# A change to a kernel

A Trainium2 kernel in raw Bass for eight cores. Each change is traced through the code before it is run; then its result is given, and at the end why.

## The inputs

From the reference program:

~~~python
kernel_name = 'mk_early_fusion_embed_d2_tok_img1024_r4_cbd2b0'
~~~

The reference program's inputs, by name, type and shape, before any split over the cores:

~~~text
x: float32 [4, 3, 224, 224]
x_txt: int32 [4, 512]
mask_BS_i1_0: int32 [4, 512]
L0_tok_weight: float32 [256, 768]
L0_tok_class_token: float32 [1, 1, 256]
L0_tok_pos_embedding: float32 [1, 1, 256]
L0_txt_emb: float32 [28, 256]
L0_txt_pca_lookup: float32 [28, 20]
L0_txt_proj_w: float32 [20, 256]
L0_txt_proj_b: float32 [256]
L0_txt_fus_w: float32 [512, 256]
L0_txt_fus_b: float32 [256]
L0_txt_ln_g: float32 [256]
L0_txt_ln_b: float32 [256]
L0_attn_Wqkv: float32 [256, 768]
L0_attn_Wproj: float32 [256, 256]
L0_attn_lambda_q1: float32 [128]
L0_attn_lambda_k1: float32 [128]
L0_attn_lambda_q2: float32 [128]
L0_attn_lambda_k2: float32 [128]
L0_ffn_w_gate: float32 [1024, 256]
L0_ffn_w_up: float32 [1024, 256]
L0_ffn_w_down: float32 [256, 1024]
L1_attn_Wq: float32 [16, 256, 64]
L1_attn_bq: float32 [16, 64]
L1_attn_Wk: float32 [16, 256, 64]
L1_attn_bk: float32 [16, 64]
L1_attn_Wv: float32 [16, 256, 64]
L1_attn_bv: float32 [16, 64]
L1_attn_Wc: float32 [1024, 256]
L1_attn_bc: float32 [256]
L1_ffn_norm1_w: float32 [256]
L1_ffn_w1: float32 [1024, 256]
L1_ffn_act_scale: float32 [1]
L1_ffn_act_bias: float32 [1]
L1_ffn_norm2_w: float32 [1024]
L1_ffn_w2: float32 [256, 1024]
~~~

## The kernel

This version passes the check below. Parts that the changes do not touch are left out, as marked.

~~~python
from contextlib import ExitStack
import concourse.bass as bass
from concourse import mybir
F32 = mybir.dt.float32
BF16 = mybir.dt.bfloat16
F32R = mybir.dt.float32r
I32 = mybir.dt.int32
ALU = mybir.AluOpType
ACT = mybir.ActivationFunctionType
AX = mybir.AxisListType
P = 128
NCORES = 8
# ... lines 13 to 20 left out
T = 1 + NPATCH + TXT
NT = -(-T // P)
# ... lines 23 to 37 left out
class Kernel:
    def __init__(self, nc, args, out, ctx):
        self.nc, self.a, self.out, self.ctx = nc, args, out, ctx
# ... lines 41 to 44 left out
        self.ident = self.sb(ctx, "ident", [P, P], BF16)
# ... lines 46 to 63 left out
    def sb(self, ctx, name, shape, dt):
        return ctx.enter_context(self.nc.sbuf_tensor(self.stage + name, shape, dt))
    def ps(self, ctx, name, shape, dt):
        return ctx.enter_context(self.nc.psum_tensor(self.stage + name, shape, dt))
    def sem(self, ctx, name):
        made = ctx.enter_context(self.nc.semaphore(self.stage + name))
        self.sems.append(made.num)
        return made
    def place_attn1(self):
        ctx, self.stage = self.ctx, "all_"
# ... lines 74 to 79 left out
    def place_parts(self):
        ctx, self.stage = self.ctx, "all_"
        self.wq_parts, self.wk_parts = [[self.sb(ctx, f"{w}_{n}", [P, 2, DC, 2, DK], F32) for n in PARTS] for w in ("wq", "wk")]
# ... lines 83 to 99 left out
                 (self.wc[:, :, :], a["L1_attn_Wc"].rearrange("(m p) n -> p m n", p=P))]
        for w, n in ((self.wq, "L1_attn_Wq"), (self.wk, "L1_attn_Wk"), (self.wv, "L1_attn_Wv")):
            for c in range(DC):
                loads.append((w[:, c, :, :], a[n][:, c * P:(c + 1) * P, :].rearrange("h p d -> p h d")))
        columns = [(self.slot_col[:, :], a["slot_positions"].rearrange("two p -> p two")),
                   (self.bq[:, :], a["L1_attn_bq"].rearrange("(m two) d -> (two d) m", two=2)),
                   (self.bk[:, :], a["L1_attn_bk"].rearrange("(m two) d -> (two d) m", two=2))]
        for dst, src in loads:
            sp.dma_start(dst, src).then_inc(self.s_attn1, 16)
        for dst, src in columns:
            sp.dma_start(dst, src, allow_slow_non_contiguous=True).then_inc(self.s_attn1, 16)
        sp.wait_ge(self.s_attn1, 16 * (len(loads) + len(columns)))
    def clear_semaphores(self):
        low, high = min(self.sems), max(self.sems) + 1
        assert len(set(self.sems)) == high - low
        with self.nc.Block() as block:
            @block.gpsimd
            def _(pool):
                pool.sem_clear(range(low, high))
WEIGHTS = ["L0_tok_weight", "L0_ffn_w_gate", "L0_ffn_w_up", "L0_ffn_w_down", "L1_ffn_w1", "L1_ffn_w2"]
TOK, GATE, UP, DOWN, W1, W2 = range(6)
FFN_WEIGHTS = (GATE, UP, DOWN, W1, W2)
PX_BLOCK = 3 * PATCH
class RawHeads:
    def __init__(self, k, ctx):
        k.stage = "raw_"
        self.raw = k.sb(ctx, "raw", [P, GROUPS, NT, 6, HD], F32)
        self.lam = k.sb(ctx, "lam", [P, 4, 128], F32)
        self.s_raw = [k.sem(ctx, f"loaded{g}") for g in range(GROUPS)]
        self.s_lam = k.sem(ctx, "lam_loaded")
        self.s_stored = k.sem(ctx, "projections_stored")
# ... lines 131 to 137 stand in the diff
    def load_group(self, sp, g):
        q_rows, k_rows, v_rows = self.rows
        for r in range(QH):
            at = g * QH * T + r * T
            sp.dma_start(self.raw[:, g, :, r, :], q_rows[at:at + TP, :].rearrange("(c p) d -> p c d", p=P)).then_inc(self.s_raw[g], 16)
        for n, rows in ((4, k_rows), (5, v_rows)):
            sp.dma_start(self.raw[:, g, :, n, :], rows[g * T:g * T + TP, :].rearrange("(c p) d -> p c d", p=P)).then_inc(self.s_raw[g], 16)
    def constants(self, pool):
        causal_mask(pool, self.mask, self.s_mask)
        pool.memset(self.zero[:, :], 0.0).then_inc(self.s_init, 1)
        pool.memset(self.stack[:, :, :, 4, 96:98], 1.0).then_inc(self.s_init, 1)
        pool.wait_ge(self.s_init, 2)
    def split(self, eng, g, step):
        s, n = g % 2, 4 * g
        eng.wait_ge(self.s_raw[g], 96)
        zeros = lambda n: self.zero[:, :].unsqueeze(2).unsqueeze(3).to_broadcast([P, NT, n, HD])
        x = self.raw[:, g, :, 0:5, :]
        t1, t2 = [self.rest[:, i, :, :, :] for i in range(2)]
        part = lambda r, i: self.stack[:, s, :, r, i * HD:(i + 1) * HD]
        q, kk, both = slice(0, 4), slice(4, 5), slice(0, 5)
        eng.tensor_tensor(part(both, 0), x, zeros(5), ALU.add).then_inc(step, 1)
        eng.wait_ge(step, n + 1)
        eng.tensor_tensor(t1, x, part(both, 0), ALU.subtract).then_inc(step, 1)
        eng.wait_ge(step, n + 2)
        eng.tensor_tensor(part(both, 3), t1, zeros(5), ALU.add).then_inc(step, 1)
        eng.wait_ge(step, n + 3)
        eng.tensor_tensor(t2, t1, part(both, 3), ALU.subtract).then_inc(step, 1)
        eng.wait_ge(step, n + 4)
        eng.tensor_tensor(part(q, 1), part(q, 0), zeros(4), ALU.add)
        eng.tensor_copy(part(q, 4), part(q, 0))
        eng.tensor_copy(part(q, 2), part(q, 3))
        eng.tensor_copy(part(q, 5), t2[:, :, q, :])
        eng.tensor_copy(part(kk, 2), part(kk, 0))
        eng.tensor_copy(part(kk, 5), part(kk, 0))
        eng.tensor_copy(part(kk, 1), part(kk, 3))
        eng.tensor_copy(part(kk, 4), t2[:, :, kk, :]).then_inc(self.s_split, 1)
def tiles_read(g):
    return min(TILES, -(-(T * (g + 1) + TP - T) * HD // 128 // P))
class Front:
    def __init__(self, k, heads, ctx):
        k.stage = "front_"
        rows = [k.a[n].shape[0] // P for n in WEIGHTS]
        cols = [k.a[n].shape[1] for n in WEIGHTS]
        self.rows, self.cols = rows, cols
        self.x = k.sb(ctx, "x", [P, HALF * PATCH], F32)
        self.w = [k.sb(ctx, f"w{i}", [P, rows[i], cols[i]], F32) for i in range(6)]
        self.tern = [k.sb(ctx, f"tern{i}", [P, rows[i], cols[i] + (P // 2 - PX_BLOCK if i == TOK else 0)], BF16) for i in range(6)]
# ... lines 185 to 195 left out
def stage_embed(k, front):
# ... lines 197 to 200 left out
    with ExitStack() as ctx:
        sb = lambda n, s, t=F32: k.sb(ctx, n, s, t)
        ps = lambda n, s, t=F32: k.ps(ctx, n, s, t)
        sem = lambda n: k.sem(ctx, n)
# ... lines 205 to 218 left out
        tab1, tab2 = [[sb(f"{n}_{part}", [VOC, D]) for part in PARTS] for n in ("tab1", "tab2")]
# ... lines 220 to 253 left out
        tok_jobs = [[(base, 4 * g + px, c, px * D + c * P) for px in range(4) for c in range(2) for base in (0, 64)] for g in range(4)]
        N_TXT, N_SMALL = 4, 2
        with nc.Block() as block:
            @block.sync
            def _(sp):
# ... lines 259 to 283 left out
                for t in range(2):
                    sp.wait_ge(s_eo, t + 1)
                    first = 1 + t * HALF
                    for r0, r1 in ((first, min(first + HALF, P)), (P, first + HALF)):
                        if r0 < r1:
                            at = r0 % P
                            sp.dma_start(k.h[at:at + r1 - r0, r0 // P, :], emb_out[r0 - first:r1 - first, t, :]).then_inc(s_h, 16)
# ... lines 291 to 293 left out
            def _(pool):
                pool.memset(k.ident[:, :], 0.0).then_inc(s_zero, 1)
                pool.memset(k.identf[:, :], 0.0).then_inc(s_zero, 1)
                pool.wait_ge(s_zero, 2)
                for m in (k.ident, k.identf):
                    pool.affine_select(out=m[:, :], in_=m[:, :], compare_op=ALU.not_equal, fill=1.0,
                                       base=0, pattern=[[-1, P]], channel_multiplier=1).then_inc(s_id, 1)
# ... lines 301 to 305 left out
                pool.iota(io_i[:, :], pattern=[[0, 1]], base=0, channel_multiplier=1).then_inc(s_tx, 1)
# ... lines 307 to 316 left out
                pool.tensor_tensor(mk[:, :], moh[:, 0:TXT], moh[:, 1:TXT + 1], ALU.add).then_inc(s_tx, 1)
                pool.wait_ge(s_tx, 9)
                pool.tensor_tensor(one_pass(win[:, :]), mk[:, :], moh[:, 2:TXT + 2], ALU.add).then_inc(s_win, 1)
            @block.scalar
            def _(act):
# ... lines 322 to 368 left out
            def _(dve):
# ... lines 370 to 375 left out
                dve.tensor_reduce(front.asum[:, TOK:TOK + 1], w[TOK][:, :, :].rearrange("p c n -> p (c n)"), AX.X, ALU.add,
                                  apply_absolute_value=True).then_inc(s_abs, 1)
                dve.wait_ge(s_x, 16 * 6)
                dve.tensor_reduce(mx[:, :], x[:, :].rearrange("p (t c) -> p t c", c=PATCH), AX.X, ALU.max,
# ... lines 380 to 383 left out
                dve.tensor_reduce(ss[:, :], y[:, :].rearrange("p (t c) -> p t c", c=PATCH), AX.X, ALU.add).then_inc(s_red, 1)
                dve.wait_ge(s_mag, 1)
                dve.tensor_scalar(w[TOK][:, :, :], w[TOK][:, :, :], -MAGIC, 1.0, ALU.add, ALU.min).then_inc(s_min, 1)
                dve.wait_ge(s_trm, 1)
                rows = lambda m: ps_st[0:HALF, m * P:(m + 1) * P].rearrange("p (b r) -> p b r", b=2)[:, :, 0:PX_BLOCK]
                dve.tensor_reduce(ssT, rows(1), AX.X, ALU.add).then_inc(s_tk, 1)
                dve.tensor_reduce(mxT, rows(0), AX.X, ALU.max).then_inc(s_tk, 1)
# ... lines 391 to 413 left out
                dve.tensor_scalar(xq[:, :], y[:, :], MAGIC, -MAGIC, ALU.add, ALU.add).then_inc(s_q, 1)
                dve.wait_ge(s_pos, 32)
                dve.tensor_tensor(clsp[:, :], cls[:, :], pos[0:1, :], ALU.add).then_inc(s_cls, 1)
# ... lines 417 to 421 left out
                for t in range(NX):
                    dve.wait_ge(s_own, t + 1)
                    dve.scalar_tensor_tensor(out=fused[:, t, :], in0=ps_o[:, t % 2, D:2 * D], scalar=rlen[:, t:t + 1],
                                             in1=fused[:, t, :], op0=ALU.mult, op1=ALU.add).then_inc(s_fu, 1)
# ... lines 426 to 437 left out
                for t in range(NX):
                    dve.wait_ge(s_nrm, t + 1)
                    dve.scalar_tensor_tensor(out=fused[:, t, :], in0=fused[:, t, :], scalar=rstd[:, t:t + 1], in1=lnb[:, :],
                                             op0=ALU.mult, op1=ALU.add).then_inc(s_bt, 1)
                for t in range(2):
                    dve.wait_ge(s_mm, t + 1)
                    dve.scalar_tensor_tensor(out=emb_out[0:HALF, t, :], in0=ps_half[t], scalar=dqw[0:HALF, t:t + 1],
                                             in1=pos[0:HALF, :], op0=ALU.mult, op1=ALU.add).then_inc(s_eo, 1)
                dve.wait_ge(front.s_w[FFN_WEIGHTS[-1]], 16)
                i = FFN_WEIGHTS[-1]
                dve.tensor_reduce(front.asum[:, i:i + 1], w[i][:, :, :].rearrange("p c n -> p (c n)"), AX.X, ALU.add, apply_absolute_value=True)
# ... lines 449 to 452 left out
            def _(pe):
# ... lines 454 to 476 left out
                def turn_tok(g):
                    if g >= 2:
                        pe.wait_ge(s_ev, g - 1)
                    for base, px, c, at in tok_jobs[g]:
                        last = pe.transpose(ps_t[base:base + P // 2, g % 2, at:at + P], tern[TOK][:, c, px * PX_BLOCK:px * PX_BLOCK + P // 2], k.ident[:, :])
# ... lines 482 to 500 left out
                for t in range(NX):
                    if t >= 2:
                        pe.wait_ge(s_fu, t - 1)
                    for words, tab, cols in ((oh, tab1, slice(0, D)), (win, tab2, slice(D, 2 * D))):
                        for n, part in enumerate(tab):
                            last = pe.matmul(ps_o[:, t % 2, cols], one_pass(words[:, P * t:P * (t + 1)]), one_pass(part[:, :]), start=(n == 0), stop=(n == 1))
# ... lines 507 to 512 left out
                    v = xq[64 * t:64 * t + PX_BLOCK, :].rearrange("p (t c) -> p t c", c=PATCH)
                    for px in range(PATCH):
                        last = pe.matmul(ps_half[t], v[:, :, px], tokT[64 * t:64 * t + PX_BLOCK, px, :],
                                         start=(px == 0), stop=(px == PATCH - 1))
                    last.then_inc(s_mm, 1)
def weight_unit(dve, k, front, which, ps_sum, s_tot, s_unit):
    lo, hi = which[0], which[-1] + 1
    dve.wait_ge(s_tot, 1)
    for i in which:
        dve.tensor_scalar(k.unit[:, i:i + 1], ps_sum[:, i:i + 1], 1.0 / (front.rows[i] * P * front.cols[i]), QEPS,
                          ALU.mult, ALU.max).then_inc(s_unit, 1)
    dve.wait_ge(s_unit, len(which))
    dve.reciprocal(front.scale[:, lo:hi], k.unit[:, lo:hi]).then_inc(s_unit, 1)
TEXT_TILE = -(-(1 + NPATCH) // P)
def norm_stats(dve, h, tiles, st6, mv, s_st, s_bn, known=None):
    todo = tiles if known is None else known
    for t in range(todo):
        dve.bn_stats(st6[:, t, :], h[:, t, :]).then_inc(s_bn, 1)
    dve.wait_ge(s_bn, todo)
    for t in range(tiles):
        dve.bn_aggr(mv[:, t, :], st6[:, t, :]).then_inc(s_st, 1)
def norm_root(act, k, tiles, mv, sd, s_st, s_sd):
    act.wait_ge(s_st, tiles)
    act.activation(sd[:, 0:tiles], mv[:, 0:tiles, 1], ACT.Sqrt, bias=k.epsc[:, 0:1]).then_inc(s_sd, 1)
def norm_recip(dve, tiles, sd, rstd, s_sd, s_rs):
    dve.wait_ge(s_sd, 1)
    dve.reciprocal(rstd[:, 0:tiles], sd[:, 0:tiles]).then_inc(s_rs, 1)
    dve.wait_ge(s_rs, 1)
GROUPS = 8
EARLY_TILES = 2
ST = 98
NG = GROUPS
# ... lines 545 to 557 stand in the diff
B_COLS = [sum(x[2] for x in t) for t in B_TILES]
B_AT = [sum(B_COLS[:n]) for n in range(len(B_TILES))]
PT_COLS = sum(B_COLS)
PIECES = sorted(((j, q, n, B_AT[u] + c) for u, t in enumerate(B_TILES) for j, q, n, c in t), key=lambda x: (x[1] >= 512, x[0]))
DIAGONAL = [n for n, (j, q, _, _) in enumerate(PIECES) if q == j * P]
# ... lines 563 to 572 stand in the diff
    k.stage = "qkv_"
    w, tern, heads = front.w, front.tern, front.heads
    with ExitStack() as ctx:
        sb = lambda n, s, t=F32: k.sb(ctx, n, s, t)
        sem = lambda n: k.sem(ctx, n)
        wqkv = front.wqkv
        mv, sd, rstd = sb("mv", [P, TILES, 2]), sb("sd", [P, TILES]), sb("rstd", [P, TILES])
        xn, xT, o = sb("xn", [P, TILES, D]), sb("xT", [P, 2, D]), sb("o", [P, TILES, 768])
        ps_x = k.ps(ctx, "ps_x", [P, 2, 512], F32)
        ps_q = k.ps(ctx, "ps_q", [P, 2, 512], F32)
        ps_kv = k.ps(ctx, "ps_kv", [P, 2, 512], F32)
        ps_w = k.ps(ctx, "ps_w", [P, 2, 1024], BF16)
        ps_sum = ps_kv[:, 1, 0:6]
        s_st, s_bn, s_sd, s_rs = sem("stats"), sem("bn"), sem("sd"), sem("rstd")
        s_xn, s_tr, s_xT, s_mm, s_oq, s_okv = sem("normed"), sem("turned"), sem("xT_ready"), sem("projected"), sem("q_out"), sem("kv_out")
        s_stored = heads.s_stored
        s_tot, s_unit, s_mag, s_min, s_tern = sem("totals_ready"), sem("unit_step"), sem("rounded"), sem("clipped_above"), sem("tern_ready")
        s_wt, s_wev = sem("weights_turned"), [sem(f"weights_out{i}") for i in range(2)]
        order = [GATE, UP, W1, DOWN, W2]
        jobs = []
        for i, dst in ((GATE, k.gateT), (UP, k.upT), (W1, k.w1T)):
            for kc in range(DC):
                jobs.append((i, [(c, kc, c * P) for c in range(FC)], dst[:, kc, :]))
        for i, dst in ((DOWN, k.downT), (W2, k.w2T)):
            for half in range(2):
                jobs.append((i, [(c, 4 * half + kc, kc * D + c * P) for kc in range(4) for c in range(DC)],
                             dst[:, 4 * half:4 * half + 4, :].rearrange("p a c -> p (a c)")))
        jobs_after = lambda t: range(2 * (t - 1), 2 * t) if t else range(0)
        with nc.Block() as block:
            @block.sync
            def _(sp):
                for t in range(TILES):
# ... lines 605 to 617 left out
            def _(pool):
# ... lines 619 to 621 left out
            def _(dve):
# ... lines 623 to 629 left out
                for t in range(TILES):
# ... lines 631 to 634 left out
                    if t < len(order):
                        dve.wait_ge(s_mag, t + 1)
                        dve.tensor_scalar(w[order[t]][:, :, :], w[order[t]][:, :, :], -MAGIC, 1.0, ALU.add, ALU.min).then_inc(s_min, 1)
# ... lines 638 to 643 left out
            def _(act):
# ... lines 645 to 670 left out
            def _(pe):
# ... lines 672 to 684 left out
                    if t >= 2:
                        pe.wait_ge(s_oq, t - 1)
                        pe.wait_ge(s_okv, t - 1)
                    for c in range(DC):
                        pe.matmul(ps_q[:, t % 2, :], xT[:, t % 2, c * P:(c + 1) * P], wqkv[:, c, 0:512], start=(c == 0), stop=(c == DC - 1))
                    for c in range(DC):
                        last = pe.matmul(ps_kv[:, t % 2, 0:256], xT[:, t % 2, c * P:(c + 1) * P], wqkv[:, c, 512:768], start=(c == 0), stop=(c == DC - 1))
                    last.then_inc(s_mm, 1)
                def turn_weights(n):
                    i, blocks, _ = jobs[n]
                    pe.wait_ge(s_tern, order.index(i) + 1)
                    if n >= 2:
                        pe.wait_ge(s_wev[n % 2], n // 2)
                    for row, col, at in blocks:
                        last = pe.transpose(ps_w[:, n % 2, at:at + P], tern[i][:, row, col * P:(col + 1) * P], k.ident[:, :])
                    last.then_inc(s_wt, 1)
                turn(0)
                for t in range(TILES):
                    if t + 1 < TILES:
                        turn(t + 1)
                    project(t)
                    for n in jobs_after(t):
                        turn_weights(n)
def stage_heads(k, front):
    nc, a = k.nc, k.a
    k.stage = "heads_"
    with ExitStack() as ctx:
        sb = lambda n, s, t=F32: k.sb(ctx, n, s, t)
        sem = lambda n: k.sem(ctx, n)
        raw = front.raw
        stack = front.stack
# ... lines 716 to 723 stand in the diff
        lam = front.lam
        lt = sb("lt", [P, 8])
        coef = sb("coef", [P, QH])
        zero, s_split = front.zero, front.s_split
        mask = front.mask
        psA = k.ps(ctx, "psA", [P, 3, 512], F32)
        psB = k.ps(ctx, "psB", [P, 2, 512], F32)
        psO = k.ps(ctx, "psO", [P, 2, 512], F32)
        psM = k.ps(ctx, "psM", [P, 512], F32)
        psQ = psMb = psM[:, :].bitcast(BF16)
        s_lt, s_le, s_coef = sem("lam_step"), sem("lam_exp"), sem("coef_ready")
# ... lines 735 to 741 stand in the diff
        with nc.Block() as block:
            @block.sync
            def _(sp):
                sp.wait_ge(front.s_stored, 48 * TILES)
                for g in range(GROUPS):
                    if tiles_read(g) > EARLY_TILES:
                        front.load_group(sp, g)
                k.load_attn1(sp)
            @block.gpsimd
            def _(pool):
                pool.wait_ge(front.s_stored, 48 * TILES)
                pool.memset(v[:, :, :, 16:17], 1.0).then_inc(s_init, 1)
                pool.memset(v[:, :, :, 17:32], 0.0).then_inc(s_init, 1)
                pool.memset(w[:, :, :, :, :], 0.0).then_inc(s_att, 4)
                def add_pairs(g, s):
                    for half, (c0, c1) in enumerate(((0, 4), (4, 6))):
                        pool.wait_ge(s_on, 2 * g + half + 1)
                        x = w[:, s, c0:c1, :, :].rearrange("p c (n two) d -> p c n two d", two=2)
                        pool.tensor_tensor(k.att[:, c0:c1, g * 32:(g + 1) * 32].rearrange("p c (n d) -> p c n d", n=2),
                                           x[:, :, :, 0, :], x[:, :, :, 1, :], ALU.add).then_inc(s_att, 1)
                front.split(pool, 1, front.s_step)
                pool.wait_ge(s_init, 2)
                def period(g):
                    s = g % 2
                    if 1 <= g <= NG:
                        pool.wait_ge(s_exp, 20 * g)
                        for piece in DIAGONAL:
                            _, _, cols, at = PIECES[piece]
                            block = e[:, 1 - s, :, at:at + min(P, cols)]
                            pool.affine_select(out=block, in_=block, compare_op=ALU.is_ge, fill=0.0, base=0,
                                               pattern=[[0, QH], [1, min(P, cols)]], channel_multiplier=-1).then_inc(s_sel, 1)
                    if g < NG:
# ... lines 774 to 776 left out
                        pool.tensor_tensor(v[:, s, :, 0:HD], raw[:, g, :, 5, :], zero[:, :].unsqueeze(2).to_broadcast([P, NT, HD]), ALU.add).then_inc(s_vc, 1)
# ... lines 778 to 783 left out
                    period(g)
            @block.scalar
            def _(act):
                def q_out(n, r):
                    act.wait_ge(s_Q, n + 1)
                    act.activation(qT[0:96, r, :], psQ[0:96, 0:TP], ACT.Copy).then_inc(s_qT, 1)
                def m_out(n, r):
                    act.wait_ge(s_M, n + 1)
                    act.activation(qT[96:98, r, 0:T + 1], psMb[96:98, 0:T + 1], ACT.Copy).then_inc(s_mT, 1)
                act.wait_ge(front.s_stored, 48 * TILES)
                for n in range(3):
                    q_out(n, n)
                m_out(0, 0)
                def period(g):
                    s = g % 2
                    if g >= 2:
                        act.wait_ge(s_pv, g - 1)
                    for r in range(QH):
                        n = 4 * g + r
                        if n == 3:
                            act.wait_ge(s_lt, 2)
                            act.activation(lt[:, 2:4], lt[:, 0:2], ACT.Exp).then_inc(s_le, 1)
                        for u in range(5):
                            act.wait_ge(s_B, 5 * n + u + 1)
                            act.activation(e[:, s, r, B_AT[u]:B_AT[u] + B_COLS[u]], psB[:, (r + u) % 2, 0:B_COLS[u]], ACT.Exp,
                                           scale=HD ** -0.5).then_inc(s_exp, 1)
                            if u == 1 and (n + 3 < 4 * NG):
                                q_out(n + 3, (r + 3) % 4)
                            if u == M_STEP - 1 and (n + 1 < 4 * NG):
                                m_out(n + 1, (r + 1) % 4)
                for g in range(NG):
                    period(g)
# ... lines 816 to 825 stand in the diff
                    dve.tensor_tensor(lv[:, :, 0, :], lv[:, :, 0, :], lv[:, :, 1, :], ALU.mult).then_inc(s_lt, 1)
                    dve.wait_ge(s_lt, 1)
                    dve.tensor_reduce(lt[:, 0:2], lv[:, :, 0, :], AX.X, ALU.add).then_inc(s_lt, 1)
                def lambda_factors():
                    dve.wait_ge(s_le, 1)
                    dve.tensor_tensor(lt[:, 4:5], lt[:, 2:3], lt[:, 3:4], ALU.subtract).then_inc(s_lt, 1)
                    dve.memset(coef[:, :], 1.0 - LAMBDA_INIT).then_inc(s_lt, 1)
                    dve.wait_ge(s_lt, 4)
                    dve.tensor_scalar(lt[:, 5:6], lt[:, 4:5], LAMBDA_INIT, -(1.0 - LAMBDA_INIT), ALU.add, ALU.mult).then_inc(s_lt, 1)
                    dve.wait_ge(s_lt, 5)
                    for r in (1, 3):
# ... lines 837 to 859 stand in the diff
                    if half == 0:
                        dve.wait_ge(s_pv, g + 1)
                    c0, c1 = ((0, 512), (512, T))[half]
                    dve.tensor_copy(oT[:, c0:c1], psO[:, half, 0:c1 - c0]).then_inc(s_oT, 1)
                def k_out(g, s):
                    dve.wait_ge(s_K, g + 1)
                    dve.tensor_copy(kT[:, s, :], psQ[0:ST, 0:TP]).then_inc(s_kT, 1)
                def o_out(g, s, half):
                    for c0, c1 in (((0, 4), (4, 6))[half],):
                        o = psM[:, 0:(c1 - c0) * P].rearrange("p (c r d) -> p c r d", r=QH, d=32)
                        dve.wait_ge(s_oturn, 2 * g + half + 1)
                        dve.reciprocal(rc[:, 0, c0:c1, :], o[:, :, :, 16]).then_inc(s_rc1, 1)
                        dve.wait_ge(s_rc1, 2 * g + half + 1)
                        dve.tensor_tensor(rc[:, 1, c0:c1, :], rc[:, 0, c0:c1, :],
                                          coef[:, :].unsqueeze(1).to_broadcast([P, c1 - c0, QH]), ALU.mult).then_inc(s_rc2, 1)
                        dve.wait_ge(s_rc2, 2 * g + half + 1)
                        dve.wait_ge(s_att, 2 * g + 2)
                        dve.tensor_tensor(w[:, s, c0:c1, :, :], o[:, :, :, 0:HD],
                                          rc[:, 1, c0:c1, :].unsqueeze(3).to_broadcast([P, c1 - c0, QH, HD]), ALU.mult).then_inc(s_on, 1)
                k_out(0, 0)
                maxima(0, 0, lambda u: None)
                maxima(1, 1, lambda u: negate(0, 0, u))
                def period(g):
                    s = g % 2
                    for r in range(QH):
                        n = 4 * g + r
                        def between(u):
                            if n + 1 < 4 * NG:
                                negate(n + 1, (r + 1) % 2, u)
                            if r == 0 and u in (2, 4) and (g >= 2):
                                o_copy(g - 2, u // 2 - 1)
# ... lines 891 to 899 left out
                        if n == 1:
                            lambda_sums()
                        if n == 4:
                            lambda_factors()
                for g in range(NG + 2):
                    period(g)
            @block.tensor
            def _(pe):
                def turn_k(g, s):
                    pe.wait_ge(s_split, g + 1)
                    for c in range(NT):
                        last = pe.transpose(psQ[0:ST, c * P:(c + 1) * P], stack[:, s, c, 4, :], k.ident[:, :])
                    last.then_inc(s_K, 1)
                def turn_q(r, s):
                    for c in range(NT):
                        last = pe.transpose(psQ[0:96, c * P:(c + 1) * P], stack[:, s, c, r, 0:96], k.ident[:, :])
                    last.then_inc(s_Q, 1)
                def turn_m(n, s):
                    pe.wait_ge(s_mS, n + 1)
                    for c in range(NT):
                        rows = Q_ROWS[c]
                        last = pe.transpose(psMb[96:98, Q_AT[c]:Q_AT[c] + rows], mS[0:rows, s, c, :], k.ident[0:rows, 0:rows])
                    last.then_inc(s_M, 1)
                def turn_o(g, half):
                    c0, c1 = ((0, 4), (4, 6))[half]
                    for c in range(c0, c1):
                        last = pe.transpose(psM[:, (c - c0) * P:(c - c0 + 1) * P], oT[:, c * P:(c + 1) * P], k.identf[:, :])
                    last.then_inc(s_oturn, 1)
                def a_tile(n, r, s, u):
                    if u == 0:
                        pe.wait_ge(s_qT, n + 1)
# ... lines 931 to 942 stand in the diff
                        pe.wait_ge(s_mT, n + 1)
                    if 5 * n + u >= 2:
                        pe.wait_ge(s_exp, 5 * n + u - 1)
                    for j, q0, cols, at in B_TILES[u]:
                        last = pe.matmul(psB[:, (r + u) % 2, at:at + cols], kT[:, s, j * P:(j + 1) * P], qT[:, r, q0:q0 + cols],
                                         start=True, stop=True)
                    last.then_inc(s_B, 1)
                def pv(g, s, piece):
                    j, q0, cols, at = PIECES[piece]
                    if piece == 0:
                        pe.wait_ge(s_vc, g + 1)
                        pe.wait_ge(s_exp, 20 * g + 20)
                        if g >= 1:
                            pe.wait_ge(s_oT, 2 * g)
                    if q0 == j * P:
                        pe.wait_ge(s_sel, NT * g + DIAGONAL.index(piece) + 1)
                    bank, c0 = q0 // 512, q0 % 512
                    final = piece == len(PIECES) - 1 or PIECES[piece + 1][1] // 512 != bank
                    for r in range(QH):
                        last = pe.matmul(psO[32 * r:32 * r + 32, bank, c0:c0 + cols], v[:, s, j, :], e[:, s, r, at:at + cols],
# ... lines 963 to 972 stand in the diff
                    for u in range(AU):
                        a_tile(n, n, 0, u)
                        if u == 0:
                            turn_q(n + 1, 0)
                turn_m(0, 0)
                def period(g):
                    s = g % 2
                    has_b, has_pv, has_o = g < NG, 1 <= g <= NG, g >= 2
                    for r in range(QH):
                        n = 4 * g + r
                        has_a, has_m, has_q = n + 2 < 4 * NG, n + 1 < 4 * NG, n + 3 < 4 * NG
                        ra, sa = (r + 2) % 4, (s if r < 2 else 1 - s)
                        if has_a:
                            a_tile(n + 2, ra, sa, 0)
                        for u in range(1, 6):
                            if has_a and u < AU:
                                a_tile(n + 2, ra, sa, u)
                            if has_b:
                                scores_b(n, r, s, u - 1)
                            if u == 2 and has_m and has_o and r in (2, 3):
                                pe.wait_ge(s_on, 2 * (g - 2) + r - 1)
                            if u == 2 and has_q:
                                if r == 1:
                                    pe.wait_ge(s_split, g + 2)
                                    pe.wait_ge(s_kT, g + 2)
                                turn_q((r + 3) % 4, s if r == 0 else 1 - s)
                            if u == M_STEP and has_m:
                                turn_m(n + 1, (r + 1) % 2)
                            if has_pv and 0 <= u - PV_STEP < PIECES_AT[r + 1] - PIECES_AT[r]:
                                pv(g - 1, 1 - s, PIECES_AT[r] + u - PV_STEP)
                        if r == 0 and (g + 1 < NG):
# ... lines 1004 to 1019 left out
def stage_proj(k):
    nc, a = k.nc, k.a
    k.stage = "proj_"
    with ExitStack() as ctx:
        sb = lambda n, s, t=F32: k.sb(ctx, n, s, t)
        sem = lambda n: k.sem(ctx, n)
# ... lines 1026 to 1039 left out
        with nc.Block() as block:
            @block.sync
            def _(sp):
# ... lines 1043 to 1055 left out
            def _(pool):
                pool.iota(row_i[:, :], pattern=[[0, 1]], base=0, channel_multiplier=1).then_inc(s_iota, 1)
# ... lines 1058 to 1060 left out
            def _(dve):
                def slot_masks():
# ... lines 1063 to 1066 left out
                    for n in range(2):
                        dve.tensor_scalar(k.later[:, n, :], k.slot_row[:, n, :], k.slot_col[:, n:n + 1], NEG, ALU.is_lt, ALU.mult).then_inc(s_later, 1)
# ... lines 1069 to 1079 left out
                for t in range(TILES):
                    dve.wait_ge(s_mm, t + 1)
                    dve.tensor_tensor(k.h[:, t, :], k.h[:, t, :], psY[:, t % 4, 0:D], ALU.add).then_inc(s_h, 1)
# ... lines 1083 to 1087 left out
            def _(act):
# ... lines 1089 to 1099 left out
            def _(pe):
# ... lines 1101 to 1133 left out
def stage_ffn(k, second):
# ... lines 1135 to 1137 left out
    with ExitStack() as ctx:
        sb = lambda n, s, t=F32: k.sb(ctx, n, s, t)
        sem = lambda n: k.sem(ctx, n)
# ... lines 1141 to 1174 left out
        with nc.Block() as block:
            @block.sync
            def _(sp):
# ... lines 1178 to 1189 left out
            def _(dve):
# ... lines 1191 to 1207 left out
                def tokens(b):
# ... lines 1209 to 1217 left out
                    dve.tensor_reduce(amax[:, ts], xh[:, ts, :], AX.X, ALU.max, apply_absolute_value=True).then_inc(s_sm, 1)
# ... lines 1219 to 1235 left out
                def rounded(t):
                    if t == 0 or not second and t < TL:
                        dve.tensor_scalar(xh[:, t, :], xh[:, t, :], inv[:, t:t + 1], MAGIC, ALU.mult, ALU.add).then_inc(s_xr if t else s_x0, 1)
                    if t == 0:
                        dve.wait_ge(s_x0, 2)
                        dve.tensor_scalar(xq[:, 0, :], xh[:, 0, :], -MAGIC, None, ALU.add).then_inc(s_xq, 1)
                def hidden(t, s):
                    for half in range(2):
                        cols = slice(512 * half, 512 * half + 512)
                        if second:
# ... lines 1246 to 1248 left out
                            dve.scalar_tensor_tensor(out=v0[:, s, cols], in0=sg[:, half, :], scalar=sab[:, 0:1], in1=sg[:, half, :],
                                                     op0=ALU.mult, op1=ALU.mult).then_inc(s_v0, 1)
                            dve.wait_ge(s_v0, 2 * t + half + 1)
                            dve.scalar_tensor_tensor(out=hm[:, s, cols], in0=v0[:, s, cols], scalar=sab[:, 1:2], in1=n2[:, cols],
                                                     op0=ALU.add, op1=ALU.mult).then_inc(s_hm, 1)
                        else:
                            dve.wait_ge(s_sg, 2 * t + half + 1)
                            dve.wait_ge(s_G, 2 * t + half + 1)
                            dve.tensor_tensor(hm[:, s, cols], sg[:, half, :], psU[:, half, :], ALU.mult).then_inc(s_hm, 1)
                def units(t, s, between):
# ... lines 1259 to 1261 left out
                    dve.tensor_reduce(c(0), hm[:, s, :], AX.X, ALU.max, apply_absolute_value=True).then_inc(s_am, 1)
                    if second:
                        dve.wait_ge(s_rt, t + 1)
                        dve.reciprocal(c(5), c(4)).then_inc(s_am, 1)
                        factor, base = c(5), 2 * t + 2
                    else:
                        factor, base = cB[:, tt], t + 1
                    between()
                    dve.wait_ge(s_am, base)
# ... lines 1271 to 1277 left out
                def last_hidden():
# ... lines 1279 to 1282 left out
                    dve.tensor_scalar(hq[:, n % 2, :], hr[:, n % 2, :], -MAGIC, None, ALU.add).then_inc(s_hq, 1)
                def accumulate(t, s):
                    tt = slice(t, t + 1)
                    dve.wait_ge(s_D, t + 1)
                    dve.scalar_tensor_tensor(out=h[:, tt, :], in0=psD[:, s:s + 1, 0:D], scalar=co[:, tt], in1=h[:, tt, :],
                                             op0=ALU.mult, op1=ALU.add).then_inc(s_h, 1)
# ... lines 1289 to 1311 left out
            def _(act):
# ... lines 1313 to 1381 left out
            def _(pool):
# ... lines 1383 to 1385 left out
                def token_out(t):
                    if t < TL:
                        pool.wait_ge(s_xr, t)
                        pool.tensor_tensor(xq[:, t, :], xh[:, t, :], uc[:, 2:3].to_broadcast([P, D]), ALU.add).then_inc(s_xq, 1)
                token_out(1)
                def turn(t, s):
                    token_out(t + 2)
                    if 1 <= t < TL:
# ... lines 1394 to 1397 left out
                        pool.tensor_tensor(hq[:, 1 - s, :], hr[:, 1 - s, :], uc[:, 2:3].to_broadcast([P, FF]), ALU.add).then_inc(s_hq, 1)
# ... lines 1399 to 1401 left out
            def _(pe):
                def turn_x(t, s):
                    pe.wait_ge(s_xq, t + 1)
                    pe.wait_ge(s_xT, t)
                    for c in range(DC):
                        last = pe.transpose(psX[:, c * P:(c + 1) * P], xq[:, t, c * P:(c + 1) * P], k.ident[:, :])
# ... lines 1408 to 1422 left out
                def turn_h(t, s):
                    pe.wait_ge(s_hq, t + 1)
                    pe.wait_ge(s_hT, t)
                    for c in range(FC):
                        last = pe.transpose(psH[:, c * P:(c + 1) * P], hq[:, s, c * P:(c + 1) * P], k.ident[:, :])
# ... lines 1428 to 1464 left out
BANK = 512
# ... lines 1466 to 1472 left out
S_BANK = [(0, 2), (0, 2), (0, 1), (2, 3), (0, 1), (2, 3)]
# ... lines 1474 to 1481 left out
K_AT = [sum(WIDTH[:j]) for j in range(NT)]
# ... lines 1483 to 1486 left out
def stage_attn1(k, heads):
    nc, a = k.nc, k.a
    k.stage = "attn1_"
    with ExitStack() as ctx:
        sb = lambda n, s, t=F32: k.sb(ctx, n, s, t)
        sem = lambda n: k.sem(ctx, n)
# ... lines 1493 to 1507 left out
        negm, sums, rs = sb("negm", [P, 2, 12]), sb("sums", [P, 2, 12]), sb("rs", [P, 2, 12])
        e = sb("e", [P, 2, 2, sum(WIDTH)])
# ... lines 1510 to 1520 left out
        s_S, s_max, s_exp, s_rcp, s_vp = sem("scores"), sem("maxima"), sem("exps"), sem("recips"), sem("vp_ready")
# ... lines 1522 to 1535 left out
        with nc.Block() as block:
            @block.gpsimd
            def _(pool):
# ... lines 1539 to 1541 left out
                pool.memset(away[:, :], NEG).then_inc(s_init, 1)
# ... lines 1543 to 1551 left out
                pool.tensor_tensor(k.hown[:, :, :], k.hown[:, :, :], bc[:, :].unsqueeze(1).to_broadcast([P, OWN_TILES, D]), ALU.add).then_inc(s_h, 1)
# ... lines 1553 to 1574 left out
            def _(act):
# ... lines 1576 to 1580 left out
                for it, what in steps():
                    s = it % 2
                    if what[0] == "S":
                        j = int(what[1])
                        rows, w = K_ROWS[j], WIDTH[j]
                        for hh in range(2):
                            u, b0 = 2 * j + hh, BANK * S_BANK[j][hh] + scores_at(j)
                            act.wait_ge(s_max, 12 * it + u + 1)
                            if j == 0 and hh == 0 and it >= 2:
                                act.wait_ge(s_pv, it - 1)
                            act.activation(e[0:rows, s, hh, K_AT[j]:K_AT[j] + w], psS[0:rows, b0:b0 + w], ACT.Exp,
                                           bias=negm[0:rows, s, u:u + 1], accum_out=sums[0:rows, s, u:u + 1]).then_inc(s_exp, 1)
# ... lines 1593 to 1607 left out
            def _(dve):
# ... lines 1609 to 1612 left out
                for t in range(TILES):
                    cols = slice(t * P, (t + 1) * P)
                    dve.wait_ge(s_xT, t + 1)
                    upper_part(dve, x_parts[0][:, :, cols], xT[:, :, cols]).then_inc(s_xu, 1)
                    dve.wait_ge(s_xu, t + 1)
                    rest_part(dve, x_parts[1][:, :, cols], xT[:, :, cols], x_parts[0][:, :, cols]).then_inc(s_xr, 1)
# ... lines 1619 to 1621 left out
                for it, what in steps():
# ... lines 1623 to 1625 left out
                    if what[0] == "S":
                        j = int(what[1])
                        rows, w = K_ROWS[j], WIDTH[j]
                        for hh in range(2):
                            u, b0 = 2 * j + hh, BANK * S_BANK[j][hh] + scores_at(j)
                            dve.wait_ge(s_S, 6 * it + j + 1)
                            dve.tensor_reduce(negm[0:rows, s, u:u + 1], psS[0:rows, b0:b0 + w], AX.X, ALU.max, negate=True).then_inc(s_max, 1)
                    elif what == "q":
# ... lines 1634 to 1636 left out
                        dve.tensor_scalar(out[:, :, 0:full].rearrange("p two (c n) -> p two c n", n=OWN),
                                          psP[:, made_at:made_at + 2 * full].rearrange("p (c two n) -> p two c n", two=2, n=OWN),
                                          bq[:, m:m + 1], DK ** -0.5, ALU.add, ALU.mult)
                        dve.tensor_scalar(out[:, :, full:OWN_T], psP[:, made_at + 2 * full:made_at + 2 * OWN_T].rearrange("p (two n) -> p two n", two=2),
                                          bq[:, m:m + 1], DK ** -0.5, ALU.add, ALU.mult).then_inc(s_qo, 1)
# ... lines 1642 to 1650 left out
                    elif what in ("v", "u"):
# ... lines 1652 to 1656 left out
                        dve.tensor_tensor(v[:, m % 2, :, :], psP[:, 0:TP].rearrange("p (c n) -> p c n", n=P),
                                          bv[:, m * P:(m + 1) * P].unsqueeze(1).to_broadcast([P, NT, P]), ALU.add).then_inc(s_vo, 1)
# ... lines 1659 to 1669 left out
                    elif what[0] == "W":
# ... lines 1671 to 1673 left out
                        dve.tensor_tensor(k.hown[:, :, :], k.hown[:, :, :], psP[:, 0:OWN_TILES * D].rearrange("p (c n) -> p c n", n=D), ALU.add).then_inc(s_h, 1)
            @block.tensor
            def _(pe):
# ... lines 1677 to 1691 left out
                def scores(it, s, j):
# ... lines 1693 to 1701 left out
                    at = [BANK * S_BANK[j][hh] + scores_at(j) for hh in range(2)]
                    if j < len(SPLIT_PIECES):
                        for b, (q0, n) in enumerate(SPLIT_PIECES[j]):
                            for i, (ki, qi) in enumerate(TERMS):
                                for hh in range(2):
                                    a0 = at[hh] + b * SPLIT_PIECES[j][0][1]
                                    pe.matmul(psS[:, a0:a0 + n], one_pass(k_parts[ki][dims[hh], s, keys]), one_pass(q_parts[qi][dims[hh], s, q0:q0 + n]),
                                              start=(i == 0), stop=False)
                    else:
                        for hh in range(2):
                            pe.matmul(psS[0:rows, at[hh]:at[hh] + 2 * Q_OWN[j]], kk[dims[hh], s, keys],
                                      q[dims[hh], s, :].rearrange("p (two n) -> p two n", two=2)[:, :, OWN * j:OWN_T], start=True, stop=False)
                    for hh in range(2):
                        for i, (a0, c0, n) in enumerate(MASKS[j]):
                            adds = away[:, :] if c0 is None else later[:, j // (NT - 1), c0:c0 + n]
                            ends = i + 1 == len(MASKS[j]) or j < len(SPLIT_PIECES) and a0 < SPLIT_PIECES[j][0][1] <= MASKS[j][i + 1][0]
                            last = pe.matmul(psS[0:rows, at[hh] + a0:at[hh] + a0 + n], k.ident[:, 0:rows], adds, start=False, stop=ends)
# ... lines 1719 to 1784 left out
                for it, what in steps():
                    s = it % 2
                    if what[0] == "S":
                        scores(it, s, int(what[1]))
# ... lines 1789 to 1816 left out
    last = [t for t in own if t < TAIL] + [TAIL - 1] * parity + [t for t in other if t < TAIL - parity]
    nowhere = [2 * P] * (P - TAIL)
    return _np.array([list(own) + list(other), list(last) + nowhere], dtype=_np.float32)
def kernel(**inputs):
# ... lines 1821 to 1825 left out
    arrays = [{} for _ in range(NCORES)]
# ... lines 1827 to 1844 left out
        rows = joined[core // 2, parity::2]
        rows[:, :] = r.results[core]["out_0"][0:rows.shape[0]]
    return joined
~~~

## The check

Each version is built for the chip and then run in the instruction-level simulator with its race detector on. The run must end, and the outputs must be finite and agree with the reference within bounds. A version can fail by a data race, a semaphore race, a deadlock, NaN or inf, wrong values, a read of memory that it has not written, or a refusal by the build. The simulator fills memory that was never written with NaN and refuses most reads of bytes that still belong to an earlier tile. The race detector takes semaphore waits and drains, with what follows from them, as order. Queue order serves between TensorE's matmuls and transposes, except in the row-tile case below; on another engine it does not order a compute instruction's write after an earlier compute instruction's read, whatever the distance. It also counts as data races, when nothing orders them, two engines on one PSUM bank and 32-partition quadrant, reads included; two matmuls from different row tiles of one tiling mode into one bank and quadrant; and two Pool instructions in which different Q7 cores both read or both write the same 16 partitions, the cores being counted from each operand's start partition. A wait on an engine's compute instruction covers its earlier compute instructions. Most reads of SBUF or PSUM bytes last written under another tensor's name are refused, padding included.

## Change 1, to the kernel above

~~~diff
--- before.py
+++ after.py
@@ -131,7 +131,7 @@
         self.stack = k.sb(ctx, "stack", [P, 2, NT, 5, ST], BF16)
         self.rest = k.sb(ctx, "rest", [P, 2, NT, 5, HD], F32)
         self.zero = k.sb(ctx, "zero", [P, 1], F32)
-        self.mask = k.sb(ctx, "mask", [P, P], BF16)
+        self.mask = k.sb(ctx, "mask", [P, BANK_COLS], BF16)
         self.s_mask = k.sem(ctx, "masks")
         self.s_init, self.s_step, self.s_split = k.sem(ctx, "constants"), k.sem(ctx, "split_step"), k.sem(ctx, "split")
         self.rows = [m.rearrange("t (c d) -> (t c) d", d=HD) for m in (k.qs, k.ks, k.vs)]
@@ -545,13 +545,16 @@
 QH = 4
 HD = 16
 LAST = T - 512
+BANK_COLS = 512
 NEG = -1e30
 LAMBDA_INIT = 0.8 - 0.6 * 2.718281828459045 ** (-0.3)
 Q_AT = [0] + [T - P * n - (P - 1) for n in range(NT - 2, -1, -1)]
 Q_ROWS = [Q_AT[1]] + [P] * (NT - 1)
 Q_END = [min(at + rows, T) for at, rows in zip(Q_AT, Q_ROWS)]
-A_TILES = [[(5, 0, 512, 0, 0)], [(4, 0, Q_AT[4], 0, 0)], [(3, 0, Q_END[3], 0, 0)], [(2, 0, Q_END[2], 0, 0), (4, Q_AT[4], P, Q_END[2], 1)],
-           [(1, 0, Q_END[1], 0, 0), (0, 0, Q_END[0], Q_END[1], 0), (5, 512, LAST, Q_END[1] + Q_END[0], 1)]]
+A_TILES = [[(5, 0, 512, 0)], [(4, 0, Q_AT[4], 0)], [(3, 0, Q_END[3], 0)], [(2, 0, Q_END[2], 0), (4, Q_AT[4], P, Q_END[2])],
+           [(1, 0, Q_END[1], 0), (0, 0, Q_END[0], Q_END[1]), (5, 512, LAST, Q_END[1] + Q_END[0])]]
+FIRST_SPLIT = 4
+FAR_UNIT = {5: 0, 4: 1}
 AU = len(A_TILES)
 B_TILES = [[(0, 0, 512, 0)], [(1, 128, 384, 0), (3, 384, 128, 384)], [(2, 256, 256, 0), (0, 512, LAST, 256)],
            [(1, 512, LAST, 0), (2, 512, LAST, LAST), (5, 640, TAIL, 2 * LAST)], [(3, 512, LAST, 0), (4, 512, LAST, LAST)]]
@@ -563,10 +566,11 @@
 PIECES_AT = [0, 0, 4, 7, 10]
 PV_STEP = 1
 M_STEP = 3
+MASK_AT = BANK_COLS - P
 def causal_mask(pool, mask, s):
     pool.memset(mask[:, :], 0.0).then_inc(s, 1)
     pool.wait_ge(s, 1)
-    pool.affine_select(out=mask[:, :], in_=mask[:, :], compare_op=ALU.is_ge, fill=NEG, base=0,
+    pool.affine_select(out=mask[:, MASK_AT:], in_=mask[:, MASK_AT:], compare_op=ALU.is_ge, fill=NEG, base=0,
                        pattern=[[-1, P]], channel_multiplier=1).then_inc(s, 1)
 def stage_qkv(k, front):
     nc, a = k.nc, k.a
@@ -716,8 +720,9 @@
         v = sb("v", [P, 2, NT, 32])
         qT = sb("qT", [ST, QH, TP], BF16)
         kT = sb("kT", [ST, 2, TP], BF16)
-        mpart, negm = sb("mpart", [P, 2, NT, 2]), sb("negm", [P, 2, NT])
+        mpart, negm = sb("mpart", [P, 2, NT - FIRST_SPLIT]), sb("negm", [P, 2, NT])
         mS = sb("mS", [P, 2, NT, 2], BF16)
+        masked = sb("masked", [P, BANK_COLS], BF16)
         e = sb("e", [P, 2, QH, PT_COLS])
         oT = sb("oT", [P, TP])
         rc, w = sb("rc", [P, 2, NT, QH]), sb("w", [P, 2, NT, QH, HD])
@@ -735,7 +740,7 @@
         s_init, s_initv = sem("constants_pool"), sem("constants_dve")
         s_vc = sem("v_copied")
         s_K, s_kT, s_Q, s_qT, s_M, s_mT = sem("k_turned"), sem("kT_ready"), sem("q_turned"), sem("qT_ready"), sem("m_turned"), sem("mT_ready")
-        s_A, s_max, s_neg, s_mh, s_mS = sem("scoresA"), sem("maxed"), sem("negated"), sem("m_high"), sem("mS_ready")
+        s_A, s_max, s_mh, s_mS = sem("scoresA"), sem("maxed"), sem("m_high"), sem("mS_ready")
         s_B, s_exp, s_pv, s_oT, s_oturn, s_on = sem("scoresB"), sem("exps"), sem("pv"), sem("oT_ready"), sem("o_turned"), sem("o_read")
         s_sel = sem("diagonal_cut")
         s_rc1, s_rc2, s_att = sem("recip"), sem("coefs"), sem("att_written")
@@ -816,10 +821,9 @@
             @block.vector
             def _(dve):
                 dve.wait_ge(front.s_stored, 48 * TILES)
-                for s in range(2):
-                    dve.memset(mpart[:, s, :, :], -3e38).then_inc(s_initv, 1)
+                dve.memset(negm[:, :, :], 0.0).then_inc(s_initv, 1)
                 dve.memset(oT[:, T:TP], 1.0).then_inc(s_initv, 1)
-                dve.wait_ge(s_initv, 3)
+                dve.wait_ge(s_initv, 2)
                 def lambda_sums():
                     dve.wait_ge(front.s_lam, 64)
                     lv = lam[:, :, :].rearrange("p (m two) n -> p m two n", two=2)
@@ -837,23 +841,30 @@
                         dve.tensor_copy(coef[:, r:r + 1], lt[:, 5:6]).then_inc(s_coef, 1)
                     dve.wait_ge(s_coef, 2)
                 def maxima(n, s, between):
+                    if n == 0:
+                        dve.wait_ge(front.s_mask, 2)
                     for u, tile in enumerate(A_TILES):
                         dve.wait_ge(s_A, AU * n + u + 1)
-                        for i, _, cols, at, part in tile:
-                            rows = Q_ROWS[i]
-                            last = dve.tensor_reduce(mpart[0:rows, s, i, part:part + 1], psA[0:rows, (AU * n + u) % 3, at:at + cols], AX.X, ALU.max)
+                        for i, k0, cols, at in tile:
+                            rows, bank = Q_ROWS[i], (AU * n + u) % 3
+                            scores, far = psA[0:rows, bank, at:at + cols], mpart[0:rows, s, i - FIRST_SPLIT:i - FIRST_SPLIT + 1]
+                            if k0 + cols < Q_END[i]:
+                                last = dve.tensor_reduce(far, scores, AX.X, ALU.max, negate=True)
+                            else:
+                                end = MASK_AT + Q_END[i] - Q_AT[i]
+                                if k0:
+                                    dve.wait_ge(s_max, AU * n + FAR_UNIT[i] + 1)
+                                last = dve.tensor_tensor_reduce(masked[0:rows, 0:cols], scores, mask[0:rows, end - cols:end], -1.0, far if k0 else 3e38,
+                                                                ALU.add, ALU.min, negm[0:rows, s, i:i + 1])
                         last.then_inc(s_max, 1)
                         between(u)
                 def negate(n, s, u):
                     if u == 0:
                         dve.wait_ge(s_max, AU * n + AU)
-                        dve.tensor_reduce(negm[:, s, :], mpart[:, s, :, :], AX.X, ALU.max, negate=True).then_inc(s_neg, 1)
-                    if u == 1:
-                        dve.wait_ge(s_neg, n + 1)
                         if n >= 2:
                             dve.wait_ge(s_M, n - 1)
                         dve.tensor_copy(mS[:, s, :, 0], negm[:, s, :]).then_inc(s_mh, 1)
-                    if u == 2:
+                    if u == 1:
                         dve.wait_ge(s_mh, n + 1)
                         dve.tensor_tensor(mS[:, s, :, 1], negm[:, s, :], mS[:, s, :, 0], ALU.subtract).then_inc(s_mS, 1)
                 def o_copy(g, half):
@@ -931,12 +942,10 @@
                     bank = (AU * n + u) % 3
                     if AU * n + u >= 3:
                         pe.wait_ge(s_max, AU * n + u - 2)
-                    for i, k0, cols, at, _ in A_TILES[u]:
-                        d, rows = Q_AT[i] - k0, Q_ROWS[i]
+                    for i, k0, cols, at in A_TILES[u]:
+                        rows = Q_ROWS[i]
                         last = pe.matmul(psA[0:rows, bank, at:at + cols], qT[0:96, r, Q_AT[i]:Q_AT[i] + rows], kT[0:96, s, k0:k0 + cols],
-                                         start=True, stop=d >= cols)
-                        if d < cols:
-                            last = pe.matmul(psA[0:rows, bank, at + d:at + cols], k.ident[:, 0:rows], mask[:, 0:cols - d], start=False, stop=True)
+                                         start=True, stop=True)
                     last.then_inc(s_A, 1)
                 def scores_b(n, r, s, u):
                     if u == 0:
@@ -963,10 +972,9 @@
                                          start=(j == 0), stop=final)
                     if piece == len(PIECES) - 1:
                         last.then_inc(s_pv, 1)
-                pe.wait_ge(front.s_mask, 2)
                 turn_k(0, 0)
                 pe.wait_ge(s_init, 2)
-                pe.wait_ge(s_initv, 3)
+                pe.wait_ge(s_initv, 2)
                 pe.wait_ge(s_kT, 1)
                 turn_q(0, 0)
                 for n in range(2):
~~~

### Trace

1. The diff, in order.
 - `self.mask` grows from `[P, P]` to `[P, 512]` BF16.
 - `A_TILES` loses its fifth field. `FIRST_SPLIT = 4` and `FAR_UNIT` are new.
 - `MASK_AT = 384`, and `affine_select` now touches `mask[:, 384:]`.
 - `mpart` becomes `[P, 2, NT - 4]`, and a BF16 scratch `masked` is added.
 - `s_neg` is removed.
 - The DVE initialisation zeroes `negm`, and `s_initv` ends at 2.
 - `maxima` uses `tensor_tensor_reduce` with `mask` and writes `negm`. `negate` loses its reduce and finishes at u = 1.
 - `a_tile` loses the mask matmul. The PE loses its `s_mask` wait and waits for `s_initv` 2.

2. Sizes. Row bounds `Q_AT[n]` stand 128 apart and `turn_m` ends at T+1. The halves, the text tiles and the six 128-row tiles fit T = 641, though the defining lines are left out. This gives Q_AT = [0, 2, 130, 258, 386, 514], Q_ROWS = [2, 128, 128, 128, 128, 128], Q_END = [2, 130, 258, 386, 514, 641], LAST = 129 and TP = 768. Each A tile stays within a bank: 512, 386, 386, 386 and 261 columns.

3. Does the mask slice cut at the same diagonal as before? The old code added the triangle at `d = Q_AT[i] - k0`.
 - i=3: end = 384+128 = 512, slice 126:512. That is 258 zeros and then the triangle, and old d = 258.
 - i=2: slice 254:512, d = 130.
 - i=1: slice 382:512, d = 2.
 - i=0: end = 386, slice 384:386, d = 0.
 - i=4 with k0=386: slice 384:512, d = 0.
 - i=5 with k0=512: end = 384+127 = 511, slice 382:511, d = 2, then 127 triangle columns.
 All six match. The far parts satisfy 512 < 641 and 386 < 514, take the plain reduce, and had no mask before.

4. Who writes `mask`? The pool's memset covers all 512 columns, and after a wait the select rewrites 384..511, raising `s_mask` to 2. `dve.wait_ge(front.s_mask, 2)` at n == 0 precedes the first DVE read. The PE reads the mask no more, so its dropped wait is not missed.

5. Arithmetic. By its argument order the new instruction forms (scores + mask) * -1, then takes a minimum starting from 3e38 or from `far`. `far` comes from a `negate=True` reduce, so it is minus the far maximum, and the minimum is minus the full maximum. Masked entries become +1e30 and lose to any real score. `negm` is FP32; only the discarded stream is BF16. The result matches the old `negm` up to the old rounding path.

6. Operands. One tensor input is PSUM (`psA`) and one is SBUF (`mask`), which respects the limit of one PSUM tensor input that the Trainium skill's PSUM page gives for VectorE. The output, the scalar and the accumulator are in SBUF, and every start partition is 0. `mask` at column 382 lies on a 2-byte boundary. The Trainium skill does not say how the builder spells this instruction.

7. `far` is built before the branch, also for i < 4: `mpart[..., -1:0]` for i=3, `-2:-1` for i=2, `-3:-2` for i=1 and `-4:-3` for i=0, on a dimension of 2. Does this reach an instruction? In each of these cases k0 = 0 and the near branch is taken, so `far if k0 else 3e38` picks the constant. The slice is computed and dropped. Under Python's slice rules it is empty or harmless. Whether the builder objects to an empty slice is not shown, so a residual risk remains.

8. `mpart` ordering. i=5 is written at u=0 (`s_max` 5n+1) and read at u=4 after `wait_ge(s_max, 5n+1)`. i=4 is written at u=1 (5n+2) and read at u=3 after a wait for 5n+2. For n=0 the values are 1 and 2; for n=31 they are 156 and 157. The next write to the same slot is in `maxima(n+2)`. Before it, `negate(n)` inside `maxima(n+1)` waits for `s_max` 5n+5, which covers the last read at u=4. The write after read is closed.

9. `negm` ordering. It is written at u=2, 3 and 4 of `maxima(n)` and read in `negate(n)` after `s_max` 5n+5, so those reads are ordered. `negate(n)` runs at u=0 and 1 of `maxima(n+1)`, and its subtract reads `negm[:, s]`. Slot s is next written at u=2 of `maxima(n+2)`. Is the subtract covered? At u=0 of `maxima(n+2)`, `negate(n+1)` waits for `s_max` 5(n+1)+5, raised by an instruction behind the subtract on the DVE. A wait on an instruction covers its earlier ones, so the order holds. For n=0 that is a wait for 10, before slot 0 is rewritten. The `maxima` call lines within `period` are left out; the printed prologue and the `between` bodies fit this order.

10. Unwritten bytes. For i=0 only rows 0..1 are written, while `tensor_copy(mS[:, s, :, 0], negm[:, s, :])` reads all 128 rows. The memset of `negm` to 0.0, with `wait_ge(s_initv, 2)`, supplies the rest. `turn_m` reads only `mS[0:rows]`. Every `mpart` slot used is written for 128 rows first.

11. `mS`. The copy still waits for `s_M` n-1 before overwriting a slot that the PE turned. The subtract waits for `s_mh` n+1. `s_mS` now rises one step sooner, so `turn_m` waits no longer than before and no new cycle arises.

12. `masked` has one slot and nobody reads it. At u=4 the i=1 write covers rows 0..127, columns 0..129, and the i=0 write follows over rows 0..1, columns 0..1, with no wait between them. The u=2 and u=3 writes overlap too. Is this a race? The check names a write after an earlier read as unordered on such a queue, and `masked` has no read at all. Both writes come from one strict FIFO queue and no value depends on which lands last. This is a write after write on one engine, which the stated rule does not list as a race; it is the most doubtful new access.

13. PSUM. The PE reuses a `psA` bank after `s_max` 5n+u-2, raised by the last reader of the tile three back, which is behind all reads of that tile. At u=4 the third reader carries the increment. Each score piece is now one matmul with start and stop, and the columns are disjoint. No accumulation is lost.

14. Semaphores and space. No printed line still uses `s_neg`, and names are allotted in sequence, so the contiguous-range assertion holds. `s_initv` gets exactly two increments. Space grows by 768 bytes for `mask` and 1024 for `masked`, less 80 for `mpart`, which is small; the total cannot be formed.

15. Weighing. Values, mask alignment and both reuse distances close. What remains is the repeated writing of `masked`, answered by the single in-order DVE queue and the absence of any reader, and the builder's view of an unused empty slice. The riskiest read is `negm` against its rewrite two steps later, closed by `dve.wait_ge(s_max, AU * n + AU)`. The forecast is that the version passes.

Verdict before the run: it passes the check (chance of passing: 69 in 100).

### Result

The version was refused by the build.

~~~text
IndexError: slice (Some(-3), Some(-2), None) for dimension 2 is out of range [0, 2] for [128, 2, 2]
  line 1814, in early_fusion_kernel: stage_heads(k, heads)
  line 821, in stage_heads: @block.vector
  line 891, in _: maxima(0, 0, lambda u: None)
  line 850, in maxima: scores, far = psA[0:rows, bank, at:at + cols], mpart[0:rows, s, i - FIRST_SPLIT:i - FIRST_SPLIT + 1]
~~~

## Trying a fix

Step 7 found this fault. In `maxima`, `far` is sliced from `mpart` before the branch; at u=4, i=1 less `FIRST_SPLIT` 4 gives the message's slice -3 to -2, out of range on dimension 2 of `[128, 2, 2]`. Only i=4 and i=5 need `far`.

~~~diff
--- before.py
+++ after.py
@@ -848,5 +848,6 @@
                         for i, k0, cols, at in tile:
                             rows, bank = Q_ROWS[i], (AU * n + u) % 3
-                            scores, far = psA[0:rows, bank, at:at + cols], mpart[0:rows, s, i - FIRST_SPLIT:i - FIRST_SPLIT + 1]
+                            scores = psA[0:rows, bank, at:at + cols]
+                            far = mpart[0:rows, s, i - FIRST_SPLIT:i - FIRST_SPLIT + 1] if i in FAR_UNIT else None
                             if k0 + cols < Q_END[i]:
                                 last = dve.tensor_reduce(far, scores, AX.X, ALU.max, negate=True)
~~~

The slice is now built only for i=4 and i=5, giving 0:1 and 1:2, and for the others k0 is 0, so 3e38 is taken and None reaches no instruction. Counts and space are unchanged. The refusal came at the first `maxima(0, 0, ...)`, so the argument order of `tensor_tensor_reduce` and the repeated writes of `masked` may still hide a second fault; the rest of the ordering closes, so passing is more likely. Chance of passing: 74 in 100.

The patched version failed with a data race.

~~~text
RaceCondition: Single-core race (core 0)
WRITE(heads_masked) without proper synchronization with prior op WRITE(heads_masked) which is DVE instruction #105, but this WRITE is only synchronized with DVE instructions through #103.
Prior Instruction I-1593 : DVE TENSOR_TENSOR_REDUCE_ADD_MIN wait:S[heads_scoresA]>=3 out=[dt.bfloat16@heads_masked_set:[[512, 128], [1, 454]], dt.float32@heads_negm_set+3:[[12, 128], [1, 1]]] in=[dt.float32@heads_psA_set+1024:[[1536, 128], [1, 454]], dt.bfloat16@raw_mask_set+58:[[512, 128], [1, 454]], 300000000000000000000000000000000000000, -1] isa_opcode=174 verify=True op_name=TENSOR_TENSOR_REDUCE_ADD_MIN rd1_en=True subdim=0 shape=CustomDveShape.TTSS imm2=0.0 row=1 perf_max=0 stateful=False 
[cut]
~~~

### A second try, on top of the first

The run shows that the first fault is gone and one it hid now shows. The prior write #105 covers 454 columns of `masked` and `negm` offset 3: i=3 at u=2. The message is cut before the later instruction. By the code the next write, i=2 at u=3, waits only for `s_A` 4; the PE raises that after `s_max` 1, which covers the far reduce of u=0, likely #103. So the one `masked` buffer, added by the change, is rewritten while #105 is unordered. At u=3 and u=4 several pieces also rewrite column 0 with no increment between. Each piece needs columns of its own within a tile, which `at` gives, and each tile a wait for the previous one. More slots would also do, but cost space.

~~~diff
--- before.py
+++ after.py
@@ -846,4 +846,6 @@
                     for u, tile in enumerate(A_TILES):
                         dve.wait_ge(s_A, AU * n + u + 1)
+                        if u >= 2:
+                            dve.wait_ge(s_max, AU * n + u)
                         for i, k0, cols, at in tile:
                             rows, bank = Q_ROWS[i], (AU * n + u) % 3
@@ -856,5 +858,5 @@
                                 if k0:
                                     dve.wait_ge(s_max, AU * n + FAR_UNIT[i] + 1)
-                                last = dve.tensor_tensor_reduce(masked[0:rows, 0:cols], scores, mask[0:rows, end - cols:end], -1.0, far if k0 else 3e38,
+                                last = dve.tensor_tensor_reduce(masked[0:rows, at:at + cols], scores, mask[0:rows, end - cols:end], -1.0, far if k0 else 3e38,
                                                                 ALU.add, ALU.min, negm[0:rows, s, i:i + 1])
                         last.then_inc(s_max, 1)
~~~

The reported 454 columns put T at 709, so the pieces take columns 0..326..454 at u=3 and 0..198..268..465 at u=4, disjoint and within 512. The new wait asks for increments that earlier DVE tiles already raise, so it cannot deadlock, and it covers every earlier write, the previous head's too. Space and counts stay. The values from `tensor_tensor_reduce` have not yet been compared, and another hidden race is possible, but the weight is on passing. Chance of passing: 82 in 100.

The patched version passed the check.

The run confirms that the checked slice and the rewriting of `masked` are closed; it was not run on a chip. The separate columns and the waits were tested only together. "each tile a wait for the previous one" is too much: tiles 0 and 1 leave `masked` alone, and at u=2 the `s_A` wait already covers all its earlier writes. The patch cures the fault; of its new waits only the one at u=2 is more order than needed.

## Why change 1 failed

The build checks an operand slice when the expression is evaluated, before a condition can discard the view; the refusal shows it. Before the change `mpart` had one place for each of the `NT` rows, so `i` was always a legal index.

The runs add a second rule: two writes of the same bytes on the DVE need order even if nobody reads them. The old reduces wrote no discarded stream, so there was no such buffer to order.

On a chip. The build refuses this version, so no program exists and nothing reaches a chip.

The trace in hindsight. Step 7 listed the right slices, down to `-4:-3`, and then closed with "Under Python's slice rules it is empty or harmless". That assumed list-like clamping for a tensor handle, which nothing printed supports. The slices `-1:0` and `-2:-1` are formed earlier, at u=2 and u=3, and were not refused; the first one refused starts before the dimension's beginning. The start -3 on a dimension of 2, and the assignment ahead of `if k0 + cols < Q_END[i]`, were both on the page. Step 15 should have ranked this first instead of `negm`.

Step 12 found the repeated writing of `masked` but argued it away: one queue and no reader do not order two writes for this check, as the second run shows. The check's text lets queue order serve only between TensorE instructions, and names write after read as one case that it does not cover elsewhere.

Step 2 fitted T = 641 to left-out lines. The 454 columns of i=3 in the race message give T = 709 with six tiles, so `Q_AT` is [0, 70, 198, 326, 454, 582], and the widths and offsets in steps 2, 3 and 12 are wrong. So are column 382 in step 6, which is 314, and the rows 0..1 of i=0 in steps 10 and 12, which are 0..69; the alignment and the need for the memset of `negm` stand. The diagonal argument of step 3 still holds: every slice that needs the triangle meets it at column 384.

To carry over. When a change shrinks a buffer to the few rows that need it, evaluate its index for every loop trip, including trips where the resulting view is discarded, because the builder here checks the slice when it is formed. Treat a discarded output in the same way: its writes need order or bytes of their own, even though nothing reads them.
